# A change to a kernel

A Trainium2 kernel in Tile. Each change is traced through the code before it is run; then its result is given, and at the end why.

## The inputs

The reference program's inputs, by name, type and shape:

~~~text
x: float32 [8, 128, 36, 36]
L0_conv_c0: float32 [1, 128, 1, 1]
L0_conv_w_x: float32 [128, 128, 1, 1]
L0_conv_b_x: float32 [128]
L0_conv_w_qx: float32 [128, 128, 3, 3]
L0_conv_w_qc: float32 [128, 128, 3, 3]
L0_conv_w_kx: float32 [128, 128, 3, 3]
L0_conv_w_kc: float32 [128, 128, 3, 3]
L0_conv_w_vx: float32 [128, 128, 3, 3]
L0_conv_w_vc: float32 [128, 128, 3, 3]
L0_conv_w_z: float32 [128, 256, 1, 1]
L0_conv_b_z: float32 [128]
L0_conv_w_n: float32 [128, 256, 1, 1]
L0_conv_b_n: float32 [128]
L0_conv_w_h: float32 [128, 384, 1, 1]
L0_conv_b_h: float32 [128]
L0_conv_w_o: float32 [128, 128, 1, 1]
L0_conv_b_o: float32 [128]
L1_attn_mask: bool [4, 512]
L1_attn_Wq: float32 [128, 128]
L1_attn_bq: float32 [128]
L1_attn_Wk: float32 [128, 128]
L1_attn_bk: float32 [128]
L1_attn_w: float32 [128]
L1_attn_bw: float32 [1]
L1_ffn_gate_w: float32 [64, 128]
L1_ffn_gate_b: float32 [64]
L1_ffn_weight1: float32 [64, 129, 512]
L1_ffn_weight2: float32 [64, 513, 128]
~~~

## The kernel

This version passes the check below. Parts that the changes do not touch are left out, as marked.

~~~python
from collections import deque
from contextlib import ExitStack
import concourse.bass as bass
import concourse.tile as tile
from concourse import mybir
from concourse.masks import make_identity
from concourse._compat import with_exitstack
F32 = mybir.dt.float32
AF = mybir.ActivationFunctionType
ALU = mybir.AluOpType
AX = mybir.AxisListType
NB, C, H, W = 8, 128, 36, 36
N = H * W
HV, WV = H - 2, W - 2
HW = W // 2
D = HV * WV
CH = 432
NCH = N // CH
RC = H // NCH
T = 108
NT = N // T
TPC = CH // T
KT = [(j, min(128, N - j)) for j in range(0, N, 128)]
NKT = len(KT)
REM = KT[-1][1]
DT = 116
DTILES = [(o, min(DT, D - o)) for o in range(0, D, DT)]
NDT = len(DTILES)
KROWS = [(0, 12), (12, 11), (23, 11)]
G = 32
E, HID, O = 64, 512, 128
NHC = HID // 128
EG = 4
NGR = E // EG
NF = 8
FIVES = 4 * 5 * (NF // 2)
SLOTS = []
# ... lines 38 to 42 left out
NP = len(SLOTS)
IN_TURN = [m + i for m in range(NF // 2) for i in (0, NF // 2)]
LAG = 3
SHIFT = 6.5
DVE_PAIRS = (1, 4, 7, 10)
TURNS = (2, 5, 8, 11)
NEXT_AT = {k: IN_TURN[i : i + 2] for k, i in zip(TURNS, (1, 3, 5, 7))}
PACE = 400
HALVES = [slice(0, 64), slice(64, 128)]
REM_BANKS = [[(q + i, rows) for i in range(2) for rows in HALVES] for q in (0, 2)]
REM_BANKS.append([(NF // 2 + i, slice(0, 128)) for i in range(4)])
REM_SLOTS = [REM_BANKS[:2], REM_BANKS[2:]]
# ... lines 55 to 83 left out
):
# ... lines 85 to 87 left out
    const = ctx.enter_context(tc.tile_pool(name="const", bufs=1))
    small = ctx.enter_context(tc.tile_pool(name="small", bufs=3))
    dram = ctx.enter_context(
        tc.tile_pool(name="dram", bufs=1, space=bass.MemoryType.DRAM)
    )
    def loaded(ap, name, pool=const, tag=None):
        t = pool.tile(list(ap.shape), F32, tag=tag or name, name=name)
        nc.sync.dma_start(t, ap)
        return t
    kd = [dram.tile([NKT, 128, NF * 128], F32, tag=f"kd{b % 2}", name=f"kd{b}") for b in range(NB)]
    tokd = [dram.tile([N, C], F32, tag=f"tokd{b % 2}", name=f"tokd{b}") for b in range(NB)]
    t2d = [dram.tile([C, N], F32, tag=f"t2d{b}", name=f"t2d{b}") for b in range(NB)]
    gd = [dram.tile([E, N], F32, tag=f"gd{b}", name=f"gd{b}") for b in range(NB)]
    pooled_s = const.tile([128, E * NB + 32 - NB], F32, tag="pooled", name="pooled")
    nc.gpsimd.memset(pooled_s[:, E * NB :], 0.0)
    pooled = pooled_s[:, : E * NB].rearrange("p (e b) -> p e b", b=NB)
    ident = const.tile([128, 128], F32, tag="ident", name="ident")
    make_identity(nc, ident)
    with ExitStack() as loop, ExitStack() as score:
        def pool(name, bufs, stack=loop, side="left", space=bass.MemoryType.SB):
            return stack.enter_context(
                tc.tile_pool(name=name, bufs=bufs, side=side, space=space)
            )
# ... lines 111 to 123 left out
        def big_tile(name):
            return big.tile([128, NT * 128], F32, tag="big", name=name)
        def chunk_tile(name):
            return chunks.tile([128, CH], F32, tag="chunk", name=name)
        def aux(name):
            return ps_n.tile([128, 512], F32, tag="n", name=name)
        xs = {}
        def load_x(b):
            xs[b] = big_tile(f"x{b}")
            nc.sync.dma_start(xs[b][:, :N], x[b])
        raw_taps, turned_taps = {}, {}
        def load_raw_taps(w, name):
            h = big_tile(name)[:, : 12 * C].rearrange("p (y j c) -> p y j c", y=3, j=4)
            g = w.rearrange("i (y x) o -> i y x o", x=3)
            g1 = chunk_tile("g1")[:, : 3 * C].rearrange("p (y c) -> p y c", y=3)
            nc.sync.dma_start(h[:, :, 0, :], g[:, :, 0, :])
            nc.sync.dma_start(h[:, :, 3, :], g[:, :, 2, :])
            nc.sync.dma_start(g1, g[:, :, 1, :])
            raw_taps[name] = (h, g1)
# ... lines 143 to 157 left out
        bw_s = const.tile([128, 1], F32, tag="bw", name="bw_s")
# ... lines 159 to 161 left out
        eps = const.tile([128, 1], F32, tag="eps", name="eps")
        nc.gpsimd.memset(eps, 1e-5)
        ones = const.tile([128, 128], F32, tag="ones", name="ones")
        nc.gpsimd.memset(ones, 1.0)
        gavg = const.tile([C, C], F32, tag="gavg", name="gavg")
# ... lines 167 to 176 left out
        pairs = const.tile([128, 2, 2], F32, tag="pairs", name="pairs")
# ... lines 178 to 182 left out
        by_key = const.tile([128, 2, REM], F32, tag="by_key", name="by_key")
# ... lines 184 to 187 left out
        xpad = one.tile([C, H + 2, W + 2], F32, tag="xpad", name="xpad")
        nc.gpsimd.memset(xpad, 0.0)
        xwin = one.tile([C, 4, (H + 2) * HW], F32, tag="xwin", name="xwin")
        for r in (0, H + 1):
            nc.gpsimd.memset(xwin[:, :, r * HW : (r + 1) * HW], 0.0)
        hb = const.tile([C, 1], F32, tag="hb", name="hb")
        def context():
# ... lines 195 to 201 left out
            vc = small.tile([C, 1], F32, tag="vc", name="vc")
# ... lines 203 to 208 left out
        LNEXP = "natural_log_exp_and_others"
        nc.scalar.preload_act_table_set(LNEXP)
        def rsqrt(dst, var):
            nc.scalar.activation(dst, var, AF.Ln, bias=eps[: var.shape[0]])
            nc.scalar.activation(dst, dst, AF.Exp, scale=-0.5)
        TAKE = (False, 0)
        def step(rest=1):
            return (False, rest)
        def matmuls(rest=0):
            return (True, rest)
        behind = [0]
        def bmm(out, lhsT, rhs, **kw):
            behind[0] += max(out.free_size(), 128) + 20
            mm(out, lhsT, rhs, **kw)
        def turned_to(out, in_, identity):
            behind[0] += 148
            nc.tensor.transpose(out, in_, identity)
        def conv_turns(taps, rows, y0, dst, inner):
# ... lines 227 to 229 left out
            for j in range(4):
# ... lines 231 to 237 left out
                for (t0, cols), used in ((even, j < 3), (odd, j > 0)):
                    if used:
                        d = dst[:, :, cols]
                        m = ps[:, :, t0 : t0 + d.shape[-1]]
                        if j == 0 or (j == 1 and cols is odd[1]):
                            nc.vector.tensor_copy(d, m)
                        elif j == 2 and cols is odd[1]:
                            nc.vector.tensor_sub(d, d, m)
                        else:
                            nc.vector.tensor_add(d, m, d)
                yield matmuls()
        def turn_taps(name, eng):
            h, g1 = raw_taps[name]
            half = chunk_tile("half")[:, : 3 * C].rearrange("p (y c) -> p y c", y=3)
            eng.tensor_add(half, h[:, :, 0, :], h[:, :, 3, :])
            eng.tensor_scalar(half, half, 0.5, None, ALU.mult)
            eng.tensor_scalar(g1, g1, 0.5, None, ALU.mult)
            eng.tensor_add(h[:, :, 1, :], half, g1)
            eng.tensor_sub(h[:, :, 2, :], half, g1)
            turned_taps[name] = dram.tile([C, 12 * C], F32, tag=name, name=f"{name}_d")
            nc.sync.dma_start(turned_taps[name], h.rearrange("p y j c -> p (y j c)"))
        def load_taps(name):
            if name in raw_taps:
                return raw_taps.pop(name)[0]
            t = big_tile(name)[:, : 12 * C]
            nc.sync.dma_start(t, turned_taps[name])
            return t.rearrange("p (y j c) -> p y j c", y=3, j=4)
        taps = {}
        def normal(b):
# ... lines 267 to 272 left out
            st = small.tile([C, NCH, 6], F32, tag="gn_st", name="gn_st")
# ... lines 274 to 276 left out
            mv = small.tile([C, 2], F32, tag="gn_mv", name="gn_mv")
# ... lines 278 to 282 left out
            gm = small.tile([C, 1], F32, tag="gm", name="gm")
            nc.vector.tensor_copy(gm, pm[:, :1])
            dev = small.tile([C, 1], F32, tag="dev", name="dev")
# ... lines 286 to 293 left out
            rs = small.tile([C, 1], F32, tag="gn_rs", name="gn_rs")
# ... lines 295 to 304 left out
            bxn = small.tile([C, 1], F32, tag="bxn", name="bxn")
# ... lines 306 to 326 left out
        def grid(t, width):
            return t.rearrange("p (a b) -> p a b", b=width)
        def conv_keys(b):
            k = convolved["k"] = big_tile("k0")
            if b == 0:
                taps["k"] = load_taps("wk_t")
            for r0, nr in KROWS:
                yield from conv_turns(
                    taps["k"], (r0, nr), 1, grid(k[:, r0 * WV : (r0 + nr) * WV], WV), True
                )
        def tanh_parts(h):
            def exp():
                nc.scalar.activation(h, h, AF.Exp, scale=2.0)
            def log():
                nc.scalar.activation(h, h, AF.Ln, bias=ones[:, 0:1])
            def share():
                nc.scalar.activation(h, h, AF.Exp, scale=-1.0)
                nc.gpsimd.tensor_scalar(h, h, -2.0, 1.0, ALU.mult, ALU.add)
            return exp, log, share
        def layer0(b):
            r = xs[b][:, :N]
# ... lines 348 to 378 left out
            for c in range(NCH):
                cols = slice(c * CH, (c + 1) * CH)
                q = chunk_tile("q0")
                for says in conv_turns(wq_t, (c * RC, RC), 0, grid(q, W), False):
                    yield says
                    if late and says == TAKE:
                        late.popleft()()
                yield matmuls(1)
# ... lines 387 to 389 left out
                def total(j):
                    n = DTILES[j][1]
                    of = ex[0] if j == 1 else tot
                    nc.gpsimd.tensor_add(tot[:n], of[:n], ex[j][:n])
# ... lines 394 to 434 left out
                nc.vector.tensor_add(px[:, :CH], px[:, :CH], ax)
                nc.vector.tensor_scalar(hp[:, cols], px[:, :CH], hb, 15.0, ALU.add, ALU.min)
                if b == 0:
                    first_chunk_done(c, hp)
# ... lines 439 to 441 left out
            if b == 0:
                return
            while late:
                yield step(1)
# ... lines 446 to 457 left out
        def signs():
            sign = big_tile("sign")[:, : NF * 128]
            nc.gpsimd.memset(sign, 0.0)
            for n, first, half in ((5, 0, sign[:, : NF * 64]), (6, FIVES, sign[:, NF * 64 :])):
                groups = NF * 64 >> n
                for r in range(n):
                    v = half.rearrange("p (g h b l) -> p g h b l", g=groups, b=2, l=2**r)
                    for bit, value in ((0, -1.0), (1, 1.0)):
# ... lines 466 to 470 left out
                        )
            return sign
        feat = {}
        def features(sign):
            for name, wt_s in zip(("a_q", "a_k"), w_in):
# ... lines 476 to 481 left out
                a = const.tile([C, NF * 128], F32, tag=name, name=name)
# ... lines 483 to 488 left out
            wb = small.tile([128, 2], F32, tag="wb", name="wb")
# ... lines 490 to 497 left out
            cs_s = const.tile([128, NF], F32, tag="cs", name="cs_s")
            fb_s = const.tile([128, NF], F32, tag="fb", name="fb_s")
# ... lines 500 to 502 left out
            absw = small.tile([128, 1], F32, tag="absw", name="absw")
            nc.vector.tensor_scalar(absw, w1_s, -1.0, None, ALU.mult)
            nc.vector.tensor_tensor(absw, absw, w1_s, ALU.max)
            yield
            psw = aux("psw")
            mm(psw[:, :1], ones, absw, start=True, stop=True)
            yield
            eb_s = const.tile([128, 1], F32, tag="eb", name="eb_s")
# ... lines 511 to 513 left out
        def tokens(b):
            r = xs.pop(b)
            tok = big_tile("tok")[:, : NKT * C].rearrange("p (t c) -> p t c", c=C)
            st = small.tile([128, NKT, 6], F32, tag="ln_st", name="ln_st")
            mv = small.tile([128, NKT, 2], F32, tag="ln_mv", name="ln_mv")
            nc.gpsimd.memset(mv, 1.0)
            yield matmuls(2)
            for g in range(0, NKT, 4):
                tp = aux("tpl")
                some = list(range(g, min(g + 4, NKT)))
                for t in some:
                    o, n = KT[t]
# ... lines 526 to 550 left out
            rs = small.tile([128, NKT], F32, tag="ln_rs", name="ln_rs")
# ... lines 552 to 555 left out
            for g in range(0, NKT, 2):
                tp = aux("tpn")
                some = list(range(g, min(g + 2, NKT)))
                for t in some:
                    o, n = KT[t]
# ... lines 561 to 572 left out
            for g in range(0, NKT, 4):
                tp = aux("tpc")
                some = list(range(g, min(g + 4, NKT)))
                for t in some:
                    o, n = KT[t]
# ... lines 578 to 584 left out
            xr = two.tile([128, C + 1], F32, tag="xr", name="xr")
# ... lines 586 to 588 left out
        def first_tokens(c, hp):
            r = xs[0][:, :N]
            if c == 0:
                xh = big_tile("xh")[:, : NKT * (C + 1)].rearrange("p (t c) -> p t c", c=C + 1)
                nc.gpsimd.memset(xh[:, :, C : C + 1], 1.0)
                xr = two.tile([128, C + 1], F32, tag="xr", name="xr")
# ... lines 595 to 608 left out
            for some in ([(0, 1, 2)], [(3, 4, 5)], [(6, 7, 8), (9, 10)])[c]:
# ... lines 610 to 615 left out
                st = small.tile([128, 3, 6], F32, tag="ln_st", name="ln_st")
                mv = small.tile([128, 3, 2], F32, tag="ln_mv", name="ln_mv")
# ... lines 618 to 637 left out
                rs = small.tile([128, 3], F32, tag="ln_rs", name="ln_rs")[:, : len(some)]
# ... lines 639 to 659 left out
        def keys(b, tiles):
            xT = prepared[b][1]
            yield matmuls(1)
            for t in tiles:
                o, n = KT[t]
                first = (b, t) == (0, order[0])
                if first:
                    kf_of[0] = kfp.tile([128, NF, 128], F32, tag="kf", name="kf")
                for q0 in (0, NF // 2):
                    some = slice(q0, q0 + NF // 2)
                    pk = aux("pk1").rearrange("p (q t) -> p q t", t=128)
                    for q in range(NF // 2):
                        bmm(pk[:, q, :n], feat["a_k"][:, (q0 + q) * 128 : (q0 + q + 1) * 128],
                           xT[:, o : o + n], start=True, stop=True)
                    yield TAKE
                    if first:
                        ks = kf_of[0][:, some, :]
                    else:
                        ks = kstp.tile([128, NF // 2, 128], F32, tag="ks", name="ks")
                    nc.scalar.activation(ks[:, :, :n], pk[:, :, :n], AF.Exp)
                    kd3 = kd[b][t].rearrange("p (q t) -> p q t", t=128)[:, some, :]
                    if n == REM:
                        for x in range(2):
                            nc.gpsimd.tensor_scalar(
                                ks[:, :, (x + 1) * n : (x + 2) * n], ks[:, :, :n],
                                pairs[:, min(q0, 1), x : x + 1], None, ALU.mult,
                            )
                        nc.sync.dma_start(kd3[:, :, : 2 * n], ks[:, :, n : 3 * n])
                    else:
                        nc.sync.dma_start(kd3, ks)
                    if q0 > 0:
                        made.add((b, t))
                    yield matmuls()
        def query_block(b, c, q, qf):
            xT = prepared[b][1]
            pq = aux("pq1")
            bmm(pq[:, :CH], feat["a_q"][:, q * 128 : (q + 1) * 128], xT[:, c * CH : (c + 1) * CH],
               start=True, stop=True)
            yield TAKE
            nc.scalar.activation(qf[:, 0, :], pq[:, :CH], AF.Exp, bias=feat["fb_s"][:, q : q + 1])
            nc.gpsimd.tensor_scalar(
                qf[:, 1, :], qf[:, 0, :], feat["cs_s"][:, q : q + 1], None, ALU.mult
            )
            yield matmuls()
# ... lines 704 to 720 left out
        def weigh(pa, i, some, es, xh, xr):
            for j in some:
                if j < NKT - 1:
                    e, v = es[j][:, i * T : (i + 1) * T], xh[:, j, :]
                else:
                    rows = slice(32 * i, 32 * i + REM)
                    e, v = es[j][rows, :T], xr[rows]
                bmm(pa, e, v, start=(j == some[0]), stop=(j == some[-1]))
        def attend(b, c, es):
            xh, _, xr = prepared[b]
            if c == 0:
                t2 = big_tile("t2").rearrange("p (t c) -> p t c", c=128)
                mv = two.tile([T, NT, 2], F32, tag="t2_mv", name="t2_mv")
# ... lines 734 to 738 left out
            for i, at in enumerate(own):
                if i in early:
                    parts, sums = (order[NKT - 2 :],), early[i]
                else:
                    parts = (range(6), range(6, NKT))
                    sums = two.tile([T, C + 1], F32, tag="sums", name="sums")
# ... lines 745 to 752 left out
                inv = small.tile([T, 1], F32, tag="inv", name="inv")
# ... lines 754 to 757 left out
                st = small.tile([T, 6], F32, tag="t2_st", name="t2_st")
# ... lines 759 to 765 left out
        def gating(b):
            yield from gate_logits(b, range(NCH))
            yield from gate_tokens(b)
        logits = {}
        def gate_logits(b, chunks):
            t2, mv = attended[b]
            if b not in logits:
                logits[b] = (
                    big_tile("probs")[:E],
                    small.tile([E, NCH], F32, tag="mx", name="mx"),
# ... lines 776 to 779 left out
            rs = small.tile([T, len(tiles)], F32, tag="t2_rs", name="t2_rs")
            rsqrt(rs, mv[:, tiles[0] : tiles[-1] + 1, 1])
            yield matmuls()
            def turned(c, name):
                tp = aux("tp2")
                for j in range(TPC):
                    turned_to(tp[:, j * T : (j + 1) * T], t2[:T, c * TPC + j, :], ident[:T, :T])
                return tp, chunk_tile(name)
            at_end = b == NB - 1 and chunks[-1] == NCH - 1
            for c in chunks:
                tp, tt = turned(c, "t2T")
                yield TAKE
                if at_end:
                    for t in tiles:
                        nc.vector.tensor_scalar(
                            t2[:T, t, :], t2[:T, t, :], mv[:, t, 0:1],
                            rs[:, t - tiles[0] : t - tiles[0] + 1], ALU.subtract, ALU.mult,
                        )
                nc.vector.tensor_copy(tt, tp[:, :CH])
                nc.sync.dma_start(t2d[b][:, c * CH : (c + 1) * CH], tt)
                yield matmuls(1)
                for j0 in () if at_end else range(0, TPC, 2):
                    tp = aux("tp3")
                    for j in (j0, j0 + 1):
                        turned_to(tp[:T, j * C : (j + 1) * C], tt[:, j * T : (j + 1) * T], ident)
                    yield TAKE
                    behind[0] += 500
                    for j in (j0, j0 + 1):
                        t = c * TPC + j
                        nc.vector.tensor_scalar(
                            t2[:T, t, :], tp[:T, j * C : (j + 1) * C],
                            mv[:, t, 0:1], rs[:, t - tiles[0] : t - tiles[0] + 1],
                            ALU.subtract, ALU.mult,
                        )
                    yield matmuls()
            for c in chunks:
                tp, xc = turned(c, "xc")
                yield TAKE
                nc.vector.tensor_copy(xc, tp[:, :CH])
                yield matmuls(2)
                pg = aux("pg")
                bmm(pg[:E, :CH], gw_s, xc, start=True, stop=True)
                yield TAKE
                nc.vector.tensor_scalar(
                    pr[:, c * CH : (c + 1) * CH], pg[:E, :CH], gb_s, None, ALU.add, ALU.max,
                    accum_out=mx[:, c : c + 1],
                )
                if b == NB - 1:
                    nc.vector.max(
                        out=pr[:, N + 8 * c : N + 8 * c + 8], in_=pr[:, c * CH : (c + 1) * CH]
                    )
                yield matmuls()
        def keep_awake(n):
            ps = aux("idle")
            for i in range(n):
                mm(ps, ones, feat["a_k"][:, :512], start=True, stop=True)
        def gate_tokens(b):
            t2, _ = attended.pop(b)
            scores, mx = logits.pop(b)
            pr = scores[:, :N]
            nm = small.tile([E, 1], F32, tag="nm", name="nm")
            yield step()
            nc.vector.tensor_reduce(nm, mx, AX.X, ALU.max, negate=True)
            yield step(2)
            top = small.tile([E, 8], F32, tag="top", name="top")
            inv = small.tile([E, 1], F32, tag="ginv", name="ginv")
            if b == NB - 1:
                each = chunk_tile("each")[:E, :E]
            tot = small.tile([E, NCH], F32, tag="tot", name="tot")
            gt = big_tile("gt")[:E, :N]
            if b == NB - 1:
                keep_awake(6)
                nc.vector.max(out=top, in_=scores[:, N : N + 8 * NCH])
                nc.vector.match_replace(out=gt, in_to_replace=top, in_values=pr, imm_value=-1e30)
                all_of = big_tile("all")[:E, :N]
                nc.scalar.activation(all_of, pr, AF.Exp, bias=nm, accum_out=tot[:, 0:1])
                nc.vector.reciprocal(inv, tot[:, 0:1])
                nc.vector.tensor_scalar(each, ident[:E, :E], inv, None, ALU.mult)
                for g in range(2):
                    cols = slice(g * N // 2, (g + 1) * N // 2)
                    nc.scalar.activation(gt[:, cols], gt[:, cols], AF.Exp, bias=nm)
                    nc.vector.tensor_sub(gt[:, cols], all_of[:, cols], gt[:, cols])
                nc.scalar.activation(all_of, gt, AF.Copy, scale=inv)
            else:
                parts = [slice(c * CH, (c + 1) * CH) for c in range(NCH)]
                tops = gt[:, : NCH * 8].rearrange("p (c k) -> p c k", k=8)
                for c, cols in enumerate(parts):
                    nc.scalar.activation(
                        pr[:, cols], pr[:, cols], AF.Exp, bias=nm, accum_out=tot[:, c : c + 1]
                    )
                    yield step()
                yield step()
                nc.vector.tensor_reduce(inv, tot, AX.X, ALU.add)
                nc.vector.reciprocal(inv, inv)
                for cols in parts:
                    yield step()
                    nc.gpsimd.tensor_scalar(pr[:, cols], pr[:, cols], inv, None, ALU.mult)
                for c, cols in enumerate(parts):
                    yield step()
                    nc.vector.max(out=tops[:, c, :], in_=pr[:, cols])
                nc.vector.max(out=top, in_=gt[:, : NCH * 8])
                yield step()
                nc.vector.match_replace(out=gt, in_to_replace=top, in_values=pr, imm_value=0.0)
                for cols in parts:
                    yield step()
                    nc.gpsimd.tensor_sub(gt[:, cols], pr[:, cols], gt[:, cols])
            nc.sync.dma_start(gd[b], all_of if b == NB - 1 else gt)
            yield matmuls(3)
            half = NT // 2
            gT = []
            if b == NB - 1:
                ps = aux("each")
                mm(ps[:T, :E], ones[:E, :T], each, start=True, stop=True)
                shares = chunk_tile("shares")[:T, :E].rearrange("p (x e) -> p x e", x=1)
                nc.vector.tensor_copy(shares[:, 0, :], ps[:T, :E])
            for g in range(2):
                tp = aux("tpg")
                for j in range(half):
                    t = g * half + j
                    turned_to(
                        tp[:T, j * E : (j + 1) * E], gt[:, t * T : (t + 1) * T], ident[:E, :E]
                    )
                yield TAKE
                gT.append(chunk_tile("gT")[:T, : half * E].rearrange("p (t e) -> p t e", e=E))
                turned_gt = tp[:T, : half * E].rearrange("p (t e) -> p t e", e=E)
                if b == NB - 1:
                    nc.vector.tensor_mul(gT[g], turned_gt, shares.to_broadcast([T, half, E]))
                else:
                    nc.vector.tensor_copy(gT[g], turned_gt)
                yield matmuls(g)
            pp = aux("ppool")
            for t in range(NT):
                bmm(pp[:, :E], t2[:T, t, :], gT[t // half][:, t % half, :],
                    start=(t == 0), stop=(t == NT - 1))
            yield TAKE
            nc.vector.tensor_copy(pooled[:, :, b], pp[:, :E])
            yield matmuls()
        res = []
        w1s, w2s, ffn_bias = {}, {}, []
        def first_weights():
            t = one.tile(list(xwin.shape), F32, tag="xwin", name="w0").rearrange(
                "p j n -> p (j n)"
            )
            w1s[0] = t[:, : EG * HID].rearrange("p (e h) -> p e h", e=EG)
            nc.sync.dma_start(w1s[0], weight1[:EG, :128, :].rearrange("e d h -> d e h"))
            b1_s = t[:E, EG * HID : (EG + 1) * HID]
            nc.sync.dma_start(b1_s, weight1[:, 128, :])
            b2_s = t[:, (EG + 1) * HID : (EG + 1) * HID + O]
            for h in range(2):
                nc.sync.dma_start(b2_s[E * h : E * (h + 1)], weight2[:, HID, :])
            ffn_bias.extend((b1_s, b2_s))
        def residuals(n):
            for b in range(n):
                res.append(big_tile("res")[:, :N])
                nc.sync.dma_start(res[b], t2d[b])
                yield step()
        def drain(*gens):
            for g in gens:
                for _ in g:
                    pass
        order = list(range(NKT - 1))
        order.insert(5, NKT - 1)
        units = [(b, c, j) for b in range(NB) for c in range(NCH) for j in order]
        slots = []
        for u, (b, c, j) in enumerate(units):
            slots += [(u, k) for k in range(len(REM_SLOTS) if j == NKT - 1 else NP)]
        kf_of, qf_of, lq_of, live = {}, {}, {}, {}
        def banks(u, k):
            return 2 if units[u][2] < NKT - 1 else len(REM_SLOTS[k])
        group_of, ends = [], set()
        for p, (u, k) in enumerate(slots):
            rem = units[u][2] == NKT - 1
            alone = not rem and k % 3 == 0
            first = alone or (k == 0 if rem else k % 3 == 1)
            group_of.append((p, 0) if first else (group_of[-1][0], banks(u, k - 1)))
            if alone or not first:
                ends.add(p)
        def prefetch(u):
            if u < len(units) and u not in kf_of:
                b, c, j = units[u]
                assert (b, j) in made
                n = 128 if j < NKT - 1 else 32
                kf = kfp.tile([128, NF, 128], F32, tag="kf", name="kf")
                nc.sync.dma_start(
                    kf[:, :, :n], kd[b][j].rearrange("p (q t) -> p q t", t=128)[:, :, :n]
                )
                kf_of[u] = kf
        def new_block(b, c, q):
            qf = qfp.tile([128, 2, CH], F32, tag="qf", name="qf")
            qf_of[b, c, q] = qf
            return query_block(b, c, q, qf)
        def products(u, k, part, outs):
            b, c, j = units[u]
            kf = kf_of[u]
            if j < NKT - 1:
                q, rows = SLOTS[k]
                for h in range(2):
                    mm(outs[h][:, :CH], kf[rows[h], q, :], qf_of[b, c, q][rows[h], part, :],
                       start=True, stop=True)
                return
            for out, bank in zip(outs, REM_SLOTS[k]):
                for i, (q, rows) in enumerate(bank):
                    mm(out[32 * i : 32 * i + 32, :CH], kf[rows, q, :32],
                       qf_of[b, c, q][rows, part, :], start=True, stop=True)
        def denominators(p):
            if p >= len(slots):
                return
            u, k = slots[p]
            d = ps_d.tile([128, 2, 512], F32, tag="d", name="d")
            n = banks(u, k)
            products(u, k, 0, [d[:, h, :] for h in range(n)])
            g, o = group_of[p]
            if g == p:
                alone = p in ends
                lq_of[g] = lp.tile(
                    [128, 2 if alone else 4, CH], F32, tag="lq1" if alone else "lq", name="lq"
                )
            lq = lq_of[g]
            nc.scalar.activation(lq[:, o : o + n, :], d[:, :n, :CH], AF.Ln)
            if p in ends:
                some = lq[:, : o + n, :]
                nc.scalar.activation(some, some, AF.Exp, scale=-1.0)
        def numerators(p):
            ns = [ps_n.tile([128, 512], F32, tag="n", name="n") for _ in range(banks(*slots[p]))]
            products(*slots[p], 1, ns)
            return [ps[:, :CH] for ps in ns]
        def ending(u):
            return nc.vector if u == len(units) - 1 else nc.gpsimd
        def terms(p, ns):
            u, k = slots[p]
            g, o = group_of[p]
            lq = lq_of[g]
            mult = nc.vector.tensor_mul
            rem = units[u][2] == NKT - 1
            if k in DVE_PAIRS and not rem:
                if k == DVE_PAIRS[0]:
                    live["d"] = acc.tile([128, CH], F32, tag="accd", name="accd")
                    mult(live["d"], ns[0], lq[:, o, :])
                    mult(ns[1], ns[1], lq[:, o + 1, :])
                    nc.vector.tensor_add(live["d"], ns[1], live["d"])
                else:
                    for h in range(2):
                        mult(ns[h], ns[h], lq[:, o + h, :])
                    for h in range(2):
                        nc.vector.tensor_add(live["d"], ns[h], live["d"])
            else:
                rp = rpp.tile([128, 2, CH], F32, tag="rp", name="rp")
                for h, n in enumerate(ns):
                    mult(rp[:, h, :], n, lq[:, o + h, :])
                if rem:
                    live.setdefault("rem", []).extend(rp[:, h, :] for h in range(len(ns)))
                elif k == 0:
                    live["r"] = rp
                elif k == 2:
                    live["p"] = acc.tile([128, 2, CH], F32, tag="accp", name="accp")
                    nc.gpsimd.tensor_add(live["p"], live["r"], rp)
                else:
                    ending(u if k == NP - 1 else 0).tensor_add(live["p"], live["p"], rp)
            if p in ends:
                lq_of.pop(g)
        def sums(u):
            s = live.pop("p")
            ending(u).tensor_add(s[:, 0, :], s[:, 0, :], s[:, 1, :])
            d = live.pop("d")
            ending(u).tensor_add(d, s[:, 0, :], d)
            return d
        es = {}
        def exps(p, u, d):
            b, c, j = units[u]
            while urgent and (b, c) != (0, 0) and len(es.get((b, c), ())) == 1:
                urgent.run(p)
            e = etp.tile([128, CH], F32, tag="e", name="e")
            nc.scalar.activation(e[:, : d.shape[-1]], d, AF.Exp, bias=feat["eb_s"])
            es.setdefault((b, c), {})[j] = e
            if (b, c) == (NB - 1, NCH - 1) and len(es[b, c]) == NKT - 2:
                urgent.append(attend_early(b, c, es[b, c]))
            if len(es[b, c]) == NKT:
                urgent.append(attend(b, c, es.pop((b, c))))
        def rem_scores(p, u, rps):
            yield matmuls()
            ps = aux("rem")
            for h, rp in enumerate(rps):
                for i in range(TPC):
                    mm(ps[32 * i : 32 * i + 32, :T], by_key.rearrange("p x m -> p (x m)"),
                       rp[:, i * T : (i + 1) * T], start=(h == 0), stop=(h == len(rps) - 1))
            behind[0] += 3 * (T + 20)
            yield TAKE
            exps(p + 2, u, ps[:, :T])
            yield matmuls()
        class Lane(deque):
            wants_matmuls, ready = True, 0
            def run(self, p):
                says = next(self[0], None)
                if says is None:
                    self.popleft()
                self.wants_matmuls, rest = says or (True, 0)
                self.ready = p + rest
            def due(self, p, wants_matmuls):
                return self and self.wants_matmuls == wants_matmuls and self.ready <= p
        first_of_all, urgent, gates, background = lanes = [Lane() for _ in range(4)]
        balance = [0]
        def take_turns(p, k):
            for lane in lanes:
                if lane.due(p, False) and (k not in DVE_PAIRS or lane is first_of_all):
                    lane.run(p)
        def matmul_turn(p, turn, among):
            balance[0] = min(balance[0] + PACE, 3 * PACE)
            while turn:
                for lane in among:
                    paced = balance[0] < 0
                    if lane is not first_of_all and paced or lane is gates and urgent:
                        continue
                    if lane.due(p, True):
                        break
                else:
                    return
                before = behind[0]
                lane.run(p)
                while lane.due(p, False):
                    lane.run(p)
                balance[0] -= behind[0] - before
        drain(normal(0))
        for name in ("wv_t", "wq_t"):
            turn_taps(name, nc.gpsimd)
        sign = signs()
        drain(conv_keys(0))
        aside = deque([context(), features(sign)])
        def first_chunk_done(c, hp):
            if c == NCH - 1:
                urgent.append(first_tokens(c, hp))
                return
            aside.append(first_tokens(c, hp))
            if c == 1:
                aside.append(keys(0, order[:1]))
                aside.extend(new_block(0, 0, q) for q in IN_TURN[:4])
        rest = 0
        for i, _ in enumerate(layer0(0)):
            if rest > 0 or i <= 24 or not aside:
                rest -= 1
                continue
            says = next(aside[0], 0)
            if says == 0:
                aside.popleft()
            elif says is not None:
                rest = 2 * says[1]
        left = list(aside)
        for i in range(4):
            next(urgent[0])
            drain(*left[i : i + 1])
        drain(*left[4:])
        first_of_all.extend(new_block(0, 0, q) for q in IN_TURN[4:])
        for p in range(LAG):
            denominators(p)
        drain(keys(0, order[1:3]))
        prefetch(1)
        urgent.appendleft(keys(0, order[3:5]))
        urgent.append(keys(0, order[5:]))
        pending = deque()
        for p, (u, k) in enumerate(slots):
            b, c, j = units[u]
            rem = j == NKT - 1
            if k == 0:
                prefetch(u + 2)
                if c == 0 and j == 1:
                    if b > 0:
                        gates.append(gating(b - 1))
                    if b == NB - 1:
                        gates.append(residuals(4))
                        first_weights()
                    if b + 1 < NB:
                        background.extend(
                            (normal(b + 1), conv_keys(b + 1), layer0(b + 1), tokens(b + 1),
                             keys(b + 1, range(NKT)))
                        )
            take_turns(p, k)
            denominators(p + LAG)
            ns = numerators(p)
            terms(p, ns)
            if pending and pending[0][0] <= p:
                exps(p, *pending.popleft()[1:])
            last = p + 1 == len(slots) or slots[p + 1][0] != u
            if j == order[-1] and u + 1 < len(units):
                for q in NEXT_AT.get(k, ()):
                    first_of_all.append(new_block(*units[u + 1][:2], q))
            elif j == order[-2] and last and u + 2 < len(units):
                first_of_all.append(new_block(*units[u + 2][:2], IN_TURN[0]))
            behind_rem = k == 0 and u > 0 and units[u - 1][2] == NKT - 1
            matmul_turn(
                p, k == 1 if rem else k in TURNS or behind_rem,
                lanes[:1] if behind_rem else lanes,
            )
            if last and rem:
                first_of_all.append(rem_scores(p, u, live.pop("rem")))
            elif last:
                pending.append((p + 7, u, sums(u)))
        while pending:
            exps(p, *pending.popleft()[1:])
        take_turns(len(slots), 0)
        assert not first_of_all and not gates and not background
        score.close()
        wts = ctx.enter_context(
            tc.tile_pool(name="wts", bufs=10, side="right", reuse_waits="tile")
        )
        hidp = ctx.enter_context(tc.tile_pool(name="hidp", bufs=2, side="right"))
        ps_last = ctx.enter_context(
            tc.tile_pool(name="ps_last", bufs=4, side="right", space=bass.MemoryType.PSUM)
        )
        to_load = deque()
        for g in range(1, NGR + 2):
            if g < NGR:
                to_load.append((w1s, g))
            if g >= 2:
                to_load.append((w2s, g - 2))
        def load_next():
            of, g = to_load.popleft()
            es = slice(g * EG, (g + 1) * EG)
            of[g] = wts.tile([128, EG, HID], F32, tag="w", name="w")
            if of is w1s:
                nc.sync.dma_start(of[g], weight1[es, :128, :].rearrange("e d h -> d e h"))
            else:
                nc.sync.dma_start(
                    of[g], weight2[es, :HID, :].rearrange("e (p c) o -> p e (c o)", c=NHC)
                )
        keep_awake(4)
        urgent.run(len(slots))
        for _ in range(10):
            load_next()
        b1_s, b2_s = ffn_bias
        drain(*urgent)
        gates = [[etp.tile([128, CH], F32, tag="e", name="gates") for _ in range(NCH)]
                 for _ in range(NB // 2)]
        def load_gates(b):
            half = slice(E * (b % 2), E * (b % 2) + E)
            for c in range(NCH):
                nc.sync.dma_start(gates[b // 2][c][half], gd[b][:, c * CH : (c + 1) * CH])
        for b in range(NB - 1):
            load_gates(b)
        drain(gate_tokens(NB - 1))
    last = ctx.enter_context(tc.tile_pool(name="last", bufs=1))
    ends_p = ctx.enter_context(tc.tile_pool(name="ends", bufs=2))
    ps_more = ctx.enter_context(
        tc.tile_pool(name="ps_more", bufs=4, space=bass.MemoryType.PSUM)
    )
    def aux(name, of=ps_last):
        return of.tile([128, 512], F32, tag="aux", name=name)
    for b in range(len(res), NB):
        res.append(big_tile("res")[:, :N])
        nc.sync.dma_start(res[b], t2d[b])
    load_gates(NB - 1)
    by_image = last.tile([O, NB, E], F32, tag="by_image", name="by_image")
    hidden, hidden_t, outs = {}, {}, deque()
    def inner(g):
        ph = aux("phid")
        of_group = ident[:E, g * EG : (g + 1) * EG].rearrange("p (q x) -> p q x", x=1)
        which = hidp.tile([E, EG * 32], F32, tag="which", name="which")
        nc.gpsimd.tensor_copy(
            which.rearrange("p (q x) -> p q x", q=EG), of_group.to_broadcast([E, EG, 32])
        )
        mm(ph, which, b1_s, start=True, stop=False)
        for q in range(EG):
            o = (g * EG + q) * NB
            mm(ph[32 * q : 32 * q + 32, :], pooled_s[:, o : o + 32], w1s[g][:, q, :],
               start=False, stop=True)
        x = hidp.tile([128, HID], F32, tag="hid", name="hid")
        nc.scalar.activation(x, ph, AF.Gelu)
        hidden[g] = x
    def turned(g):
        x = hidden.pop(g)
        pt = aux("phT", ps_more)
        for c in range(NHC):
            nc.tensor.transpose(pt[:, c * 128 : (c + 1) * 128], x[:, c::NHC], ident)
        xt = hidp.tile([128, NHC, 128], F32, tag="hidT", name="hidT")
        nc.vector.tensor_copy(xt.rearrange("p c b -> p (c b)"), pt)
        hidden_t[g] = xt
    def outer(g):
        xt = hidden_t.pop(g)
        po = aux("pout")[:, :O]
        for c in range(NHC):
            for q in range(EG):
                mm(po[32 * q : 32 * q + 32, :], xt[:, c, 32 * q : 32 * q + 32],
                   w2s[g][:, q, c * O : (c + 1) * O],
                   start=(c == 0), stop=(c == NHC - 1))
        of_group = ends_p.tile([128, O], F32, tag="outs", name="outs")
        nc.vector.tensor_copy(of_group, po)
        outs.append((g, of_group))
    def sort_outs():
        g, of_group = outs.popleft()
        pt = aux("poT", ps_more)[:, :128]
        nc.tensor.transpose(pt, of_group, ident)
        nc.vector.tensor_copy(
            by_image[:, :, g * EG : (g + 1) * EG].rearrange("o b q -> o q b"),
            pt.rearrange("o (q x) -> o q x", q=EG)[:, :, :NB],
        )
    for g in range(NGR + 2):
        if g < NGR:
            inner(g)
        if 0 <= g - 2:
            outer(g - 2)
        if 0 <= g - 1 < NGR:
            turned(g - 1)
        if len(outs) > 1 or g == NGR + 1:
            sort_outs()
        for _ in range(min(1 + (g >= 2), len(to_load))):
            load_next()
    while outs:
        sort_outs()
    eos = []
    for h in range(NB // 2):
        pt = aux("peo", ps_more)[:, :O]
        nc.tensor.transpose(
            pt, by_image[:, 2 * h : 2 * h + 2, :].rearrange("o b e -> o (b e)"), ident
        )
        eos.append(last.tile([128, O], F32, tag=f"eo{h}", name="eo"))
        nc.vector.tensor_add(eos[h], pt, b2_s)
    for h in range(NB // 2):
        for c in range(NCH):
            cols = slice(c * CH, (c + 1) * CH)
            pfs = [aux("pf", of)[:, :CH] for of in (ps_last, ps_more)]
            for i in range(2):
                half = slice(E * i, E * i + E)
                mm(pfs[i], eos[h][half], gates[h][c][half], start=True, stop=True)
            for i in range(2):
                r = res[2 * h + i][:, cols]
                if i == 1 and c < NCH - 1:
                    held = ends_p.tile([128, CH], F32, tag="held", name="held")
                    nc.scalar.activation(held, pfs[i], AF.Copy)
                    nc.gpsimd.tensor_add(r, held, r)
                else:
                    nc.vector.tensor_add(r, pfs[i], r)
        for b in (2 * h, 2 * h + 1):
            nc.sync.dma_start(out[b], res[b])
def kernel(**inputs):
    import numpy as _np
    import concourse.bacc as _bacc
    import concourse.tile as _tile
    from concourse import mybir as _mybir
    from concourse.bass_utils import run_bass_kernel_spmd as _run
    a = {name: _np.asarray(v) for name, v in inputs.items()}
    def taps(w):
        return w.transpose(1, 2, 3, 0).reshape(C, 9, C)
    def column(v):
        return v.reshape(-1, 1)
    conv = {k[len("L0_conv_") :]: v for k, v in a.items() if k.startswith("L0_conv_")}
    att = {k[len("L1_attn_") :]: v for k, v in a.items() if k.startswith("L1_attn_")}
    weight1, weight2 = a["L1_ffn_weight1"], a["L1_ffn_weight2"]
    laid = {
        "x": a["x"].reshape(NB, C, N),
        "c0": conv["c0"].reshape(C, 1),
        "w_x": conv["w_x"].reshape(C, C).T,
        "b_x": column(conv["b_x"]),
        "w_q": taps(conv["w_qx"]),
        "w_k": taps(conv["w_kx"]),
        "w_v": taps(conv["w_vx"]),
        "w_vc": taps(conv["w_vc"]),
        "w_h": conv["w_h"].reshape(C, 3, C).transpose(2, 1, 0),
        "b_h": column(conv["b_h"]),
        "w_o": conv["w_o"].reshape(C, C).T,
        "b_o": column(conv["b_o"]),
        "wq1": att["Wq"].T,
        "bq1": column(att["bq"]),
        "wk1": att["Wk"].T,
        "bk1": column(att["bk"]),
        "w1v": column(att["w"]),
        "bw": att["bw"].reshape(1, 1),
        "gate_w": a["L1_ffn_gate_w"].T,
        "gate_b": column(a["L1_ffn_gate_b"]),
        "weight1": weight1,
        "bias1": weight1[:, 128, :].reshape(E, NHC, 128).transpose(2, 0, 1),
        "weight2": weight2,
        "bias2": weight2[:, HID, :].T,
    }
    nc = _bacc.Bacc("TRN2", target_bir_lowering=False, num_devices=1)
    arrays, args = {}, []
    for name, v in laid.items():
        v = _np.ascontiguousarray(v)
        arrays[f"in_{name}_dram"] = v
        args.append(
            nc.dram_tensor(
                f"in_{name}_dram", v.shape, _mybir.dt.from_np(v.dtype), kind="ExternalInput"
            ).ap()
        )
    args.append(nc.dram_tensor("out_0_dram", (NB, C, N), F32, kind="ExternalOutput").ap())
    with _tile.TileContext(nc) as tc:
        kernel_body(tc, *args)
    r = _run(nc, [arrays], core_ids=[0])
    return r.results[0]["out_0_dram"].reshape(NB, C, H, W)
~~~

## The check

Each version is built for the chip and then run in the instruction-level simulator with its race detector on. The run must end, and the outputs must be finite and agree with the reference within bounds. A version can fail by a data race, a semaphore race, a deadlock, NaN or inf, wrong values, a read of memory that it has not written, or a refusal by the build. The simulator fills memory that was never written with NaN and refuses most reads of bytes that still belong to an earlier tile. Tile gives a tile its slot at its first write; tiles of one tag take their slots in the order in which the code first writes them, while other ready work may be reordered; a deadlock over slots is found when the kernel is built. The race detector takes semaphore waits and drains, with what follows from them, as order. Queue order serves between TensorE's matmuls and transposes, except in the row-tile case below; on another engine it does not order a compute instruction's write after an earlier compute instruction's read, whatever the distance. It also counts as data races, when nothing orders them, two engines on one PSUM bank and 32-partition quadrant, reads included; two matmuls from different row tiles of one tiling mode into one bank and quadrant; and two Pool instructions in which different Q7 cores both read or both write the same 16 partitions, the cores being counted from each operand's start partition. A wait on an engine's compute instruction covers its earlier compute instructions. Most reads of SBUF or PSUM bytes last written under another tensor's name are refused, padding included.

## Change 1, to the kernel above

~~~diff
--- before.py
+++ after.py
@@ -981,9 +981,12 @@
                 for i, (q, rows) in enumerate(bank):
                     mm(out[32 * i : 32 * i + 32, :CH], kf[rows, q, :32],
                        qf_of[b, c, q][rows, part, :], start=True, stop=True)
-        def denominators(p):
-            if p >= len(slots):
-                return
+        ahead = [0]
+        def denominators(upto):
+            for p in range(ahead[0], min(upto + 1, len(slots))):
+                one_of_denominators(p)
+            ahead[0] = max(ahead[0], upto + 1)
+        def one_of_denominators(p):
             u, k = slots[p]
             d = ps_d.tile([128, 2, 512], F32, tag="d", name="d")
             n = banks(u, k)
@@ -1128,8 +1131,7 @@
             drain(*left[i : i + 1])
         drain(*left[4:])
         first_of_all.extend(new_block(0, 0, q) for q in IN_TURN[4:])
-        for p in range(LAG):
-            denominators(p)
+        denominators(LAG - 1)
         drain(keys(0, order[1:3]))
         prefetch(1)
         urgent.appendleft(keys(0, order[3:5]))
@@ -1164,8 +1166,11 @@
             elif j == order[-2] and last and u + 2 < len(units):
                 first_of_all.append(new_block(*units[u + 2][:2], IN_TURN[0]))
             behind_rem = k == 0 and u > 0 and units[u - 1][2] == NKT - 1
+            turn = k == 1 if rem else k in TURNS or behind_rem
+            if turn:
+                denominators(p + LAG + 1)
             matmul_turn(
-                p, k == 1 if rem else k in TURNS or behind_rem,
+                p, turn,
                 lanes[:1] if behind_rem else lanes,
             )
             if last and rem:
~~~

### Trace

1. The diff, hunk by hunk.
   - Hunk 1 turns `denominators(p)` into `denominators(upto)`, with a counter `ahead`, and moves the old body into `one_of_denominators(p)`. That body touches `ps_d` (tag d), `lp` (tags lq1 and lq), `lq_of`, `kf_of` and `qf_of`.
   - Hunk 2 replaces the prologue loop over `range(LAG)` by `denominators(LAG - 1)`.
   - Hunk 3 computes `turn` first. When it is true, the hunk calls `denominators(p + LAG + 1)` before `matmul_turn`. The call `denominators(p + LAG)` after `take_turns` stays.

2. Counter. With `ahead[0] = 0`, `denominators(2)` emits 0, 1, 2 and sets `ahead` to 3. At p=0 `denominators(3)` emits 3, at p=1 it emits 4, and at p=2 it emits 5. Then k=2 is in TURNS, so `denominators(6)` emits 6 and `ahead` becomes 7. At p=3 `denominators(6)` has the range 7..6, which is empty, and `max(7, 7)` leaves 7. At p=4 it emits 7. At the end `min(upto + 1, len(slots))` stops the range. No slot is skipped or repeated, and `lq_of` is filled once per group.

3. Turn condition. The old argument `k == 1 if rem else k in TURNS or behind_rem` parses as (k==1) if rem, else (k in TURNS or behind_rem). The new assignment parses the same way, so turns fall on the same p as before.

4. The lq slots. Does the extra early slot keep one more group live? Denominator p+4 is emitted after `terms(p)`. In the old order it was emitted at p+1, before `terms(p+1)`. The set of unconsumed groups is the same.
   - Middle trip, k=2: slot 6 is alone and takes lq1, while slot 3's lq1 is live, so two are live. Before, at p=3, it was 3 and 6 as well.
   - Around the rem unit, k=11 of j=4: the next slots are rem0, rem1, next0, next1, so next1 opens an lq tile beside the rem group, making two. Before, at rem0, it was the same pair.
   - Behind rem, at next0: slot next4 opens a group while (1,2) is live, so two again.
   The count does not grow, whatever `bufs` the omitted pool lines give.

5. The d slots. `d` is released by its Ln, which follows its matmuls. For their `d` slot, slot p+4's matmuls wait only for earlier Ln instructions of the same chain. Those Ln instructions wait for lq slots freed by `terms` already emitted. No cycle comes from this. The banks belong to a separate pool tag, so `ns` tiles are not touched.

6. Key tiles. `prefetch(u + 2)` runs at k=0 of u. The furthest reach is from k=11 of j=4 across the two rem slots to next1, which is unit u+2 and already prefetched. From rem1, next3 is in u+1. At the start, `kf_of[0]` is filled by `keys(0, order[:1])`, which is drained before the loop, and slot 6 still belongs to unit 0. Key operands are present.

7. Query tiles, in the steady state. Do the `qf` writes for the next chunk come before the earlier read?
   - IN_TURN = [0, 4, 1, 5, 2, 6, 3, 7].
   - IN_TURN[0] is queued after unit order[-2] ends. It runs at the turn k=2 of unit order[-1], with IN_TURN[1:3] queued just before that same turn. The others run at k=5, 8 and 11.
   - The new read at k=8 is next slot 0, and the one at k=11 is next slot 3.
   - By the count in step 9 and the order IN_TURN, slot 3 wants q=1 (at the latest q=5), written at k=2 or k=5.
   - `first_of_all` is exempt from pacing, so these blocks do run at their turns.
   The steady state holds.

8. Query tiles, at the very start. Before the loop, `aside.extend(new_block(0, 0, q) for q in IN_TURN[:4])` gives q = 0, 4, 1, 5. These generators are drained, so their `qf` tiles are written. The remaining q = 2, 6, 3, 7 come from `first_of_all.extend(new_block(0, 0, q) for q in IN_TURN[4:])`. `new_block` makes the tile and sets `qf_of[b, c, q] = qf`, but the writes are inside the generator `query_block`: the Exp into `qf[:, 0, :]` and the Pool product into `qf[:, 1, :]`. A generator body does nothing until its lane runs. When does the lane first run?
   - At p=0 and p=1 `turn` is false (k is 0 and 1, u=0).
   - `take_turns` runs a lane only where `wants_matmuls` is False, and a fresh Lane has True.
   - The drains of `keys(0, ...)` and `prefetch(1)` do not touch `first_of_all`.
   The first run is `matmul_turn` at p=2.

9. Which q does slot 6 read? The lines that fill SLOTS are left out, so the count must come from printed lines.
   - `signs` gives n=5 for the first `NF * 64` = 512 columns, 512>>5 = 16 groups over q 0..3, which is four 32-row groups per q. It gives n=6 for the other half, 8 groups over q 4..7, two 64-row groups per q.
   - REM_BANKS agrees: 8 half-row entries for q 0..3 and 4 whole entries for q 4..7, each doubled by the two `pairs` masks, giving 16 + 8 = 24.
   - `products` handles two row groups of one q per slot. So q 0..3 take 2 slots each and q 4..7 take 1 each, 12 in all, which fits TURNS ending at 11.
   - The four blocks {0, 4, 1, 5} therefore cover 2+1+2+1 = 6 slots. The passing code emits slots 0 to 5 before the p=2 turn, so those six are exactly slots 0..5. Slot 6 must use one of 2, 6, 3, 7.

10. The consequence at p=2. Changed order: `denominators(5)`, numerators and terms of 2, then `denominators(6)`, and only then `matmul_turn`, which runs the four pending blocks. `products(6, part 0)` reads `qf_of[0, 0, q][rows[h], 0, :]`. The dictionary entry exists, so there is no KeyError. The Exp that fills `qf[:, 0, :]` is later in program order. Tile tracks dependencies from the access history, so the read has no earlier write to wait on, and the later Exp is made to follow the read instead. The tile has not even received a slot by a write. In the passing code slot 6 came at p=3, after the turn at p=2, so the write preceded it.

11. Other places. The move ahead of `sums(u)`, the append of `rem_scores`, and `prefetch` at k=0 touches none of the operands of `denominators`. No new operand kind, dtype, row tile or pool appears, and the hunk adds no space.

12. Weighing. The step 10 read is certain on every schedule, because it is fixed by trace order and depends on no timing. It concerns bytes of a `qf` tile that nothing has written under that name. NaN downstream would be another face of it, but an unwritten read is met first. The forecast is a read of memory never written, at slot 6 of the first unit.

Verdict before the run: it reads memory that it has not written, or goes out of bounds (chance of passing: 4 in 100).

### Result

The version read memory that it had not written, or went out of bounds.

~~~text
RuntimeError: Attempt to read data for sbuf tensor qf_990 (id: 122) accessed memory that's uninitialized
~~~

## Trying a fix

Step 10 found it: the unwritten `qf_990` (id 122) is likely the `qf` tile of slot 6, read at p=2 before the turn that fills it. The repair must hold back that first early call only; every later turn finds its blocks already written.

~~~diff
--- before.py
+++ after.py
@@ -1168,5 +1168,5 @@
             behind_rem = k == 0 and u > 0 and units[u - 1][2] == NKT - 1
             turn = k == 1 if rem else k in TURNS or behind_rem
-            if turn:
+            if turn and p > TURNS[0]:
                 denominators(p + LAG + 1)
             matmul_turn(
~~~

At p=2 the turn now runs all four pending blocks, unpaced, and p=3 emits slot 6 after them. The early call at p=5 reaches slot 9, whose block exists. At a chunk's end, five blocks precede next slot 0 and seven precede next slot 3. Live `lq` groups, `d` tiles and space do not grow. A slot-order fault in left-out pool sizes remains the small risk. Chance of passing: 90 in 100.

The patched version passed the check.

The pass confirms that the early call at p=2 alone set off the fault: the patch withholds only that call, and the calls at p=5, 8 and 11 of the first unit run. It cures the fault, since slot 6 is now emitted at p=3, after its block is written. Given up is one early emission. The block counts rest on left-out SLOTS lines, and the patched version was not run on a chip.

## Why change 1 failed

The rule is that most reads of SBUF or PSUM need a write traced before them; it comes from the message and the check's text. Setting `qf_of` in `new_block` writes nothing: the Exp sits in `query_block`. In the passing kernel slot 6 is emitted at p=3 by `denominators(p + LAG)`, after the turn at p=2. By the code's order a chip would also be harmed, because the matmul would take stale bytes and the Exp would come after it (not run).

The trace in hindsight. The verdict before the run was right. Steps 8 to 10 decided it: the fresh generators have written nothing, and the first turn comes at p=2, after the added emission. The count of six slots for q 0, 4, 1, 5 in step 9 was inferred from `signs` and `REM_BANKS`, since the SLOTS lines are left out; step 7's "slot 3 wants q=1 (at the latest q=5)" rests on the same inference. The message confirms an unwritten `qf`, and the patched version, which keeps the early call from p=5 on, supports steps 4 to 6 and the conclusion of step 7 for the steady state. Step 7 is wrong on one point: the block of `IN_TURN[0]` is appended in the last slot of unit `order[-2]`, before that slot's `matmul_turn`, so by the count in step 9 (k=11, which is in `TURNS`) it runs in that turn and not at k=2 of unit `order[-1]`. The block is written earlier than step 7 says, so its conclusion stands.

To carry over. When a change emits a consumer earlier than a scheduling turn that runs producer generators, trace the first trips separately from the steady state, and check that the producer's body, not just its tile or dictionary entry, has run before the read.
